# A change to a kernel

A Trainium2 kernel in raw Bass. Each change is traced through the code before it is run; then its result is given, and at the end why.

## The inputs

From the reference program:

~~~python
kernel_name = 'mk_recurrent_d1_jaxref_r4_e008f3'
_drawn_inputs = setup_inputs
def setup_inputs(seed: int=0):
    np.random.seed(seed)
    _w = jnp.asarray
    def _L0_attn_setup():
        import jax, jax.numpy as jnp
        import numpy as np
        D_MODEL = 256
        N_STATE = 256
        def _ssm_scan(A, B_x):
            a = jnp.broadcast_to(A, B_x.shape)
            def combine(c1, c2):
                a1, b1 = c1
                a2, b2 = c2
                return (a1 * a2, a2 * b1 + b2)
            _, h = jax.lax.associative_scan(combine, (a, B_x), axis=1)
            return h
        key = jax.random.key(seed)
        k_x, k_A, k_Bw, k_Bb, k_Cw, k_Cb = jax.random.split(key, 6)
        x = jax.random.normal(k_x, (8, 512, D_MODEL), dtype=jnp.float32)
        log_A = jax.random.normal(k_A, (N_STATE,), dtype=jnp.float32) * 0.1 - 1.0
        bnd_B = 1.0 / np.sqrt(D_MODEL)
        B_w = jax.random.uniform(k_Bw, (N_STATE, D_MODEL), minval=-bnd_B, maxval=bnd_B, dtype=jnp.float32)
        B_b = jax.random.uniform(k_Bb, (N_STATE,), minval=-bnd_B, maxval=bnd_B, dtype=jnp.float32)
        bnd_C = 1.0 / np.sqrt(N_STATE)
        C_w = jax.random.uniform(k_Cw, (D_MODEL, N_STATE), minval=-bnd_C, maxval=bnd_C, dtype=jnp.float32)
        C_b = jax.random.uniform(k_Cb, (D_MODEL,), minval=-bnd_C, maxval=bnd_C, dtype=jnp.float32)
        return {'x': x, 'log_A': log_A, 'B_w': B_w, 'B_b': B_b, 'C_w': C_w, 'C_b': C_b}
    _L0_attn_in = _L0_attn_setup()
    def _L0_ffn_setup():
        import jax, jax.numpy as jnp
        import numpy as np
        B, S, H, I, E, TOP_K = (1, 512, 256, 512, 8, 2)
        key = jax.random.key(seed)
        ks = jax.random.split(key, 6)
        x = jax.random.normal(ks[0], (B, S, H), dtype=jnp.float32)
        Wr = jax.random.normal(ks[1], (H, E), dtype=jnp.float32) * (1.0 / np.sqrt(H))
        br = jnp.zeros((E,), dtype=jnp.float32)
        W1 = jax.random.normal(ks[2], (E, H, I), dtype=jnp.float32) * (1.0 / np.sqrt(H))
        W3 = jax.random.normal(ks[3], (E, H, I), dtype=jnp.float32) * (1.0 / np.sqrt(H))
        W2 = jax.random.normal(ks[4], (E, I, H), dtype=jnp.float32) * (1.0 / np.sqrt(I))
        return {'x': x, 'Wr': Wr, 'br': br, 'W1': W1, 'W3': W3, 'W2': W2}
    _L0_ffn_in = _L0_ffn_setup()
    _d = {'L0_attn_x': _L0_attn_in['x'], 'L0_attn_log_A': _L0_attn_in['log_A'], 'L0_attn_B_w': _L0_attn_in['B_w'], 'L0_attn_B_b': _L0_attn_in['B_b'], 'L0_attn_C_w': _L0_attn_in['C_w'], 'L0_attn_C_b': _L0_attn_in['C_b'], 'L0_ffn_Wr': _L0_ffn_in['Wr'], 'L0_ffn_br': _L0_ffn_in['br'], 'L0_ffn_W1': _L0_ffn_in['W1'], 'L0_ffn_W3': _L0_ffn_in['W3'], 'L0_ffn_W2': _L0_ffn_in['W2']}
    _x0 = _d['L0_attn_x']
    _d['L0_attn_x'] = jax.random.normal(jax.random.fold_in(jax.random.key(seed), 1), (8, 1024, 256), dtype=_x0.dtype)
    del _x0
    return _d
def setup_inputs(seed=0):
    import zlib
    import numpy as np
    out = dict(_drawn_inputs(seed))
    spreads = {'L0_ffn_br': (0.0, 0.293)}
    factors = {'L0_attn_log_A': 64.0, 'L0_attn_B_b': 8.0, 'L0_attn_C_b': 6.491}
    for name, (base, spread) in spreads.items():
        noise = np.random.default_rng([zlib.crc32(name.encode()), seed]).standard_normal(out[name].shape)
        drawn = base * np.exp(spread * noise) if base else spread * noise
        out[name] = jnp.asarray(drawn.astype(out[name].dtype))
    for name, factor in factors.items():
        out[name] = (out[name] * factor).astype(out[name].dtype)
    return out
~~~

## The kernel

This version passes the check below. Parts that the changes do not touch are left out, as marked.

~~~python
from contextlib import ExitStack, contextmanager
import concourse.bass as bass
from concourse import mybir
P = 128
BATCH, SEQ, D = 8, 1024, 256
E, I = 8, 512
N_STATE = 256
EPS = 1e-5
T = BATCH * SEQ
TILES = T // P
CT = 4
CHUNKS = TILES // CT
CW = CT * P
KD = D // P
KI = I // P
KN = N_STATE // P
TW = 2 * P
EXP_TILES = 2 * T // TW + E - 1
SLOT_TILES = EXP_TILES * TW // P
SLOTS = SLOT_TILES * P
PAIRS = 2 * TILES
W_COLS = 2 * KD * I + KI * D
W3_AT, W2_AT = KD * I, 2 * KD * I
W_PARTS = ((0, KD * I), (W3_AT, KD * I), (W2_AT, KI * D))
LO_AT = W2_AT
LN_GROUPS = ((0, 2), (2, 4), (4, 8), (8, 12), (12, 14), (14, 16))
LN_GROUP = [n for n, (a, b) in enumerate(LN_GROUPS) for c in range(a, b)]
XN_HOME = CHUNKS - 2
# ... lines 29 to 39 stand in the diff
def loop(eng, start, end, step):
    with eng.Fori(0, (end - start) // step) as n:
        yield n * step + start
def build(nc, x, log_A, B_w, B_b, C_w, C_b, Wr, br, W1, W3, W2, out):
    f32, f32r, bf16, i32 = mybir.dt.float32, mybir.dt.float32r, mybir.dt.bfloat16, mybir.dt.int32
# ... lines 45 to 54 stand in the diff
            return where.enter_context(nc.sbuf_tensor(name, shape, dt))
        def sem(name):
            return ctx.enter_context(nc.semaphore(name))
# ... lines 58 to 69 stand in the diff
            xnT = sb("xnT", [P, CHUNKS, KD, CW], f32, head)
            scratch = sb("scratch", [P, 2 * CT * D], f32, head)
# ... lines 72 to 74 left out
            stats = sb("stats", [P, 4, CT, 6], f32, head)
            meanvar = sb("meanvar", [P, CHUNKS, CT, 2], f32, head)
            rstd = sb("rstd", [P, CHUNKS, CT], f32, head)
# ... lines 78 to 83 left out
        with ExitStack() as mid:
            raw = sb("raw", [P, W_COLS], f32, mid)
            W_sb = sb("W_sb", [P, 2 * W_COLS], f32r, mid)
            xg = sb("xg", [P, XG_RING, 2, D], f32, mid)
            xh = sb("xh", [P, KD * TW], f32r, mid)
            xl = sb("xl", [P, KD * TW], f32r, mid)
            hbuf = sb("hbuf", [P, KI * TW], f32, mid)
            hh = sb("hh", [P, 2, KI * TW], f32r, mid)
# ... lines 92 to 97 stand in the diff
            CwT = sb("CwT", [P, KN * D], f32, tail)
            Cb_rows = sb("Cb_rows", [P, 2 * D], f32r, tail)
# ... lines 100 to 111 stand in the diff
            at = cursor[0]
            cursor[0] += cols
            assert cursor[0] <= BATCH * KN * SEQ
            v = h_sb[:, at:at + cols]
            return v if dt == f32 else v.bitcast(dt)
        Bw_raw = xnT[:, CHUNKS - 1, 0, :].rearrange("p (k d) -> p k d", k=KN)
        root, newton = xnT[:, CHUNKS - 1, 1, 0:TILES], xnT[:, CHUNKS - 1, 1, TILES:3 * TILES]
        before = late(P)
        ones = late(P)
        iota_bf = late(SLOT_TILES // 2, bf16)
        iota_f = late(SLOT_TILES)
        token_val = late(2)
        rank_desc = late(E)
        slot = tab[3][:, 2 * SLOT_TILES:2 * SLOT_TILES + PAIRS]
        slot_lo, slot_hi = late(PAIRS), late(PAIRS)
        m1, m2 = late(TILES), late(TILES)
        key = tab[3][:, 512 - TILES:512]
        total, tiles_of, ends, starts, base = late(E), late(E), late(E), late(E), late(E)
        total_i = late(E, i32)
        edge, edge_lo, edge_hi = late(4), late(4), late(4)
        edge_i, edge_part = late(4, i32), late(4, i32)
        logitsT = h_sb[:, cursor[0]:cursor[0] + 2 * CW]
        L_ring = late(OH_RING * P // 2, bf16).rearrange("p (r c) -> p r c", r=OH_RING)
        R_ring = late(OH_RING * SLOT_TILES // 2, bf16).rearrange("p (r c) -> p r c", r=OH_RING)
        wide = [tab[1 + n // 3][:, (n % 3) * SLOT_TILES:(n % 3 + 1) * SLOT_TILES] for n in range(8)]
        hist, cum, val, t0, t1, t2 = wide[0], wide[1], wide[2], wide[3], wide[4], wide[5]
# ... lines 138 to 140 left out
        bank = [ctx.enter_context(nc.psum_tensor(f"bank{n}", [P, 512], f32)) for n in range(8)]
# ... lines 142 to 144 left out
        ps_gate, ps_up, ps_xT, ps_y = (bank[0], bank[1]), (bank[2], bank[3]), bank[4], (bank[5], bank[7])
        x_loaded = [sem(f"x_loaded{c}") for c in range(CHUNKS)]
        small_loaded = sem("small_loaded")
        bw_loaded = sem("bw_loaded")
        xn_stored = [sem(f"xn_stored{b}") for b in range(BATCH)]
        consts_ready = sem("consts_ready")
        pool_step = sem("pool_step")
        A_ready = sem("A_ready")
        BwT_psum, BwT_ready = sem("BwT_psum"), sem("BwT_ready")
        stats_ready, meanvar_ready, root_ready, rstd_ready = sem("stats_ready"), sem("meanvar_ready"), sem("root_ready"), sem("rstd_ready")
        xn_dve_ready, xn_pool_ready, xn_act_ready = sem("xn_dve_ready"), sem("xn_pool_ready"), sem("xn_act_ready")
        xnT_psum, xnT_ready, router_done = sem("xnT_psum"), sem("xnT_ready"), sem("router_done")
# ... lines 157 to 163 stand in the diff
        tiles_ready = sem("tiles_ready")
        bx_psum, bx_ready = sem("bx_psum"), sem("bx_ready")
        raw_loaded = [sem(f"raw_loaded{n}") for n in (1, 3, 2)]
        w_high = [sem(f"w_high{n}") for n in (1, 3, 2)]
        w_low = [sem(f"w_low{n}") for n in (1, 3, 2)]
        xg_loaded = [sem(f"xg_loaded{q}") for q in range(XG_RING)]
        xT_psum, xh_ready, xl_ready = sem("xT_psum"), sem("xh_ready"), sem("xl_ready")
# ... lines 171 to 183 stand in the diff
        def wait_apart(eng, semaphore, value):
            eng.wait_ge(semaphore, value)
            eng.sem_inc(waits_passed, 1)
        def w_part(n, low):
            at, cols = W_PARTS[n]
            if n == 2:
                return W_sb[:, 2 * at:2 * (at + cols)].rearrange("p (k s d) -> p k s d", k=KI, s=2)[:, :, low, :]
            return W_sb[:, low * LO_AT + at:low * LO_AT + at + cols]
        def raw_part(n):
            at, cols = W_PARTS[n]
# ... lines 194 to 196 left out
        def _(eng):
# ... lines 198 to 201 left out
            for c in range(CHUNKS):
                eng.dma_start(x_sb[:, c * CT:(c + 1) * CT, :], x_v[:, c * CT:(c + 1) * CT, :]).then_inc(x_loaded[c], 16)
            for c in range(CHUNKS):
                wait_xn(c)
# ... lines 206 to 211 stand in the diff
                    if e:
# ... lines 213 to 247 stand in the diff
            def link(ins):
                done[0] += 1
                ins.then_inc(pool_step, 1)
                eng.wait_ge(pool_step, done[0])
# ... lines 252 to 256 left out
            eng.memset(Wr_q[:, :, :], 0.0)
            eng.iota(iota_bf, [[1, SLOT_TILES]], base=0, channel_multiplier=0, allow_small_or_imprecise_dtypes=True)
            eng.iota(iota_f, [[1, SLOT_TILES]], base=0, channel_multiplier=0, allow_small_or_imprecise_dtypes=True)
            eng.iota(token_val, [[P, 2]], base=1, channel_multiplier=1, allow_small_or_imprecise_dtypes=True)
            eng.iota(minus_val[:, :], [[0, 1]], base=-1 - P, channel_multiplier=-1, allow_small_or_imprecise_dtypes=True)
            eng.iota(rank_desc, [[-1, E]], base=E, channel_multiplier=0, allow_small_or_imprecise_dtypes=True)
            done[0] += 2
            eng.wait_ge(pool_step, done[0])
            eng.affine_select(out=ident[:, :], in_=ident[:, :], compare_op=ALU.not_equal, fill=1.0, base=0,
                              pattern=[[-1, P]], channel_multiplier=1)
            eng.affine_select(out=before, in_=before, compare_op=ALU.is_gt, fill=0.0, base=0,
                              pattern=[[1, P]], channel_multiplier=-1).then_inc(consts_ready, 1)
            for c in range(CHUNKS):
                wait_apart(eng, rstd_ready, LN_GROUP[c] + 1)
                for t in POOL_TILES:
# ... lines 272 to 277 stand in the diff
            for table, part, test in ((tile_expert, pool_t, ALU.is_ge), (tile_first, pool_v, ALU.is_equal)):
                link(eng.tensor_scalar(part, tile_no, starts[:, 1:2], None, test))
                for e in range(2, E):
# ... lines 281 to 309 stand in the diff
            eng.dma_start(Wr_sb[:, :, :], Wr.rearrange("(k p) e -> p k e", p=P)).then_inc(small_loaded, 16)
            eng.dma_start(A_sb[:, :], log_A.rearrange("(m p) -> p m", p=P), allow_slow_non_contiguous=True).then_inc(small_loaded, 16)
            eng.dma_start(Bb_sb[:, :], B_b.rearrange("(m p) -> p m", p=P), allow_slow_non_contiguous=True).then_inc(small_loaded, 16)
            eng.dma_start(br_sb[:, :], br.rearrange("(a e) -> a e", a=1).broadcast_to([P, E])).then_inc(small_loaded, 16)
            def keep_xnT(c):
                eng.wait_ge(xnT_psum, c + 1)
                for k in range(KD):
                    last = eng.activation(xnT[:, c, k, :], bank[c % 2 * 2 + k][:, :], ACT.Copy)
                last.then_inc(xnT_ready, 1)
            def keep_logits(g):
# ... lines 320 to 322 left out
                eng.activation(logitsT[:, g % 2 * CW:(g % 2 + 1) * CW], ps_logitsT[:, :], ACT.Copy).then_inc(logitsT_ready, 1)
# ... lines 324 to 328 left out
            def scale_xn(c):
                eng.wait_ge(rstd_ready, LN_GROUP[c] + 1)
                for t in ACT_TILES:
                    last = eng.activation(xn_of(c)[:, t, :], x_sb[:, c * CT + t, :], ACT.Identity,
                                          scale=rstd[:, c, t:t + 1], bias=shift[:, c, t:t + 1])
# ... lines 334 to 337 left out
            eng.activation(BwT[:, :, :], bank[5][:, :].rearrange("p (k n) -> p k n", k=KD), ACT.Copy).then_inc(BwT_ready, 1)
            eng.wait_ge(small_loaded, 64)
            eng.activation(Wr_q[:, :, 0:E], Wr_sb[:, :, :], ACT.Copy).then_inc(Wr_ready, 1)
# ... lines 341 to 350 left out
            def keep_bx(c0, q, m):
                eng.wait_ge(bx_psum, 2 * (c0 + q) + m + 1)
                if isinstance(c0, int) and q == m == 0 and c0 < XN_HOME:
                    eng.wait_ge(xn_stored[c0 // 2], 32)
                eng.activation(h_half(c0, q)[:, m, :], bank[2 * q + m][:, :], ACT.Identity,
                               bias=Bb_sb[:, m:m + 1]).then_inc(bx_ready, 1)
            for c in range(BX_BEFORE):
# ... lines 358 to 364 stand in the diff
                r, n = ACT_PAIRS[k] % OH_RING, s * BX_PAIRS + ACT_PAIRS[k]
                eng.wait_ge(onehot_used, n + 1)
                for v, value in ((0, slot_lo), (1, slot_hi)):
                    last = eng.activation(distance[:, v, :], iota_bf, ACT.Abs, bias=value[:, bass.ds(n, 1)], scale=-1.0)
                last.then_inc(near_ready, 1)
                eng.wait_ge(near_ready, s * len(ACT_PAIRS) + k + 1)
                eng.activation(L_ring[:, r, :], distance[:, 0, 0:P], ACT.Relu, bias=token_val[:, 1:2], scale=minus_val[:, :])
                eng.activation(R_ring[:, r, :], distance[:, 1, :], ACT.Relu, bias=ones[:, 0:1], scale=-1.0).then_inc(onehot_act_ready, 1)
# ... lines 373 to 385 left out
            def high(n):
                eng.activation(w_part(n, 0), raw_part(n), ACT.Copy).then_inc(w_high[n], 1)
            def is_first(i):
                return eng.value_load(tile_first[0:1, bass.ds(i, 1)], min_val=0, max_val=1)
            def high_if(first, i, n):
                with eng.If(first > 0):
                    e = eng.value_load(tile_expert[0:1, bass.ds(i, 1)], min_val=1, max_val=E - 1)
                    eng.wait_ge(raw_loaded[n], e * 16 + 16)
                    high(n)
# ... lines 395 to 400 stand in the diff
            eng.wait_ge(tables_ready, 1)
            eng.wait_ge(tiles_ready, 2)
            for q in range(2):
                for m in range(KN):
                    keep_bx(CHUNKS - 2, q, m)
            def x_high(i):
                eng.wait_ge(xT_psum, i + 1)
                eng.activation(xh[:, :], ps_xT[:, :], ACT.Copy).then_inc(xh_ready, 1)
            def silu(i, n):
                if not isinstance(i, int) or i:
                    eng.wait_ge(hl_ready, 2 * i + (n - 1))
                eng.wait_ge(gate_psum, 2 * i + (n + 1))
                eng.activation(hbuf[:, n * 512:(n + 1) * 512], ps_gate[n][:, :], ACT.Silu).then_inc(silu_ready, 1)
# ... lines 414 to 422 stand in the diff
                eng.wait_ge(rows_cleared, 1)
                for n in range(2):
                    eng.activation(Cb_rows[0:1, n * D:(n + 1) * D], Cb_raw[0:1, :], ACT.Copy).then_inc(Cb_ready, 1)
                eng.wait_ge(CwT_psum, 1)
                eng.activation(CwT[:, :], bank[6][:, :], ACT.Copy).then_inc(CwT_ready, 1)
            def expert_step(i, r, y=True, gate=True, xT=True):
                if y:
                    first = is_first(i)
                if xT:
# ... lines 432 to 438 stand in the diff
                    return
                for n in range(2):
# ... lines 441 to 453 left out
            with loop(eng, 3, EXP_TILES - 2, 2) as i0:
                for n in range(2):
                    expert_step(i0 + n, (n + 1) % 2)
            last = EXP_TILES - 1
# ... lines 458 to 474 stand in the diff
            def link(ins, between=lambda: None):
                done[0] += 1
                ins.then_inc(dve_step, 1)
                between()
                eng.wait_ge(dve_step, done[0])
# ... lines 480 to 489 left out
            def invert_root(n, a, b, between):
                mean, var = meanvar[:, a:b, :, 0], meanvar[:, a:b, :, 1]
                r0, t0, t1 = (v[:, at + a * CT:at + b * CT].rearrange("p (c t) -> p c t", t=CT)
# ... lines 493 to 499 left out
                eng.scalar_tensor_tensor(out=shift[:, a:b, :], in0=mean, scalar=-1.0, in1=r, op0=ALU.mult, op1=ALU.mult).then_inc(rstd_ready, 1)
# ... lines 501 to 527 left out
            eng.wait_ge(xnT_psum, CHUNKS)
# ... lines 529 to 544 left out
            eng.tensor_tensor(m2, m2, m1, ALU.subtract).then_inc(top2_ready, 1)
# ... lines 546 to 560 left out
            eng.tensor_tensor(T1, T1, T3, ALU.mult).then_inc(slots_ready, 1)
            link(eng.tensor_tensor(T2, T2, T3, ALU.mult))
            by_choice = slot.rearrange("p (j k) -> p j k", k=2)
            eng.tensor_reduce(by_choice[:, :, 0], T1, AX.X, ALU.add)
            link(eng.tensor_reduce(by_choice[:, :, 1], T2, AX.X, ALU.add))
            def halves(value, value_i, part, lo, hi):
                link(eng.tensor_copy(value_i, value))
                link(eng.tensor_single_scalar(part, value_i, P - 1, ALU.bitwise_and))
                link(eng.tensor_copy(lo, part))
# ... lines 570 to 578 stand in the diff
            def one_hots(r, lo, hi, v, sem_ready):
                if v is None:
                    eng.tensor_scalar(L_ring[:, r, :], iota_bf[:, 0:P], lo, None, ALU.is_equal)
                else:
                    eng.tensor_scalar(L_ring[:, r, :], iota_bf[:, 0:P], lo, v, ALU.is_equal, ALU.mult)
# ... lines 584 to 589 stand in the diff
            link(eng.tensor_tensor_scan(t0, ones[:, 0:1].broadcast_to([P, SLOT_TILES]), ps_cum[:, SLOT_TILES:2 * SLOT_TILES], 0.0, ALU.mult, ALU.add))
            link(eng.tensor_tensor(t0, t0, ps_cum[:, SLOT_TILES:2 * SLOT_TILES], ALU.subtract))
            link(eng.tensor_tensor(cum, t0, ps_cum[:, 0:SLOT_TILES], ALU.add))
            with eng.Fori(0, PAIRS // BX_PAIRS) as s:
                for at in range(BX_PAIRS):
                    if at not in ACT_PAIRS:
                        n, r = s * BX_PAIRS + at, at % OH_RING
                        eng.wait_ge(onehot_used, n + 1)
                        one_hots(r, slot_lo[:, bass.ds(n, 1)], slot_hi[:, bass.ds(n, 1)], token_val[:, r % 2:r % 2 + 1], onehot_ready)
# ... lines 599 to 604 stand in the diff
            link(eng.tensor_single_scalar(t1_i, t0_i, 7, ALU.logical_shift_right))
            link(eng.tensor_copy(t1, t1_i))
# ... lines 607 to 617 stand in the diff
                return eng.value_load(tile_first[0:1, bass.ds(i, 1)], min_val=0, max_val=1)
            def low_if(first, i, n):
                with eng.If(first > 0):
                    e = eng.value_load(tile_expert[0:1, bass.ds(i, 1)], min_val=1, max_val=E - 1)
# ... lines 622 to 626 left out
            def mul_up(i, n):
# ... lines 628 to 630 left out
                eng.tensor_tensor(half, half, ps_up[n][:, :], ALU.mult).then_inc(h_ready, 1)
# ... lines 632 to 635 left out
            def add_y(i, r, stored):
                for t in range(2):
# ... lines 638 to 644 stand in the diff
                    add_y(i - 1, 1 - r, stored)
# ... lines 646 to 668 left out
            eng.wait_ge(bx_ready, 2 * CHUNKS)
            def step_and_scan(i0, n, **how):
                expert_step(i0 + n, n % 2, **how)
                h_b = h_sb[:, bass.ds(i0 * (KN * SEQ // 4), KN * SEQ)]
                at = n * CW
                if n % 2:
                    eng.wait_ge(scan_done, i0 + n)
                eng.tensor_tensor_scan(h_b[:, at:at + CW], A_sb[:, n // 2:n // 2 + 1].broadcast_to([P, CW]),
                                       h_b[:, at:at + CW], h_b[:, at - 1:at] if n % 2 else 0.0,
                                       ALU.mult, ALU.add).then_inc(scan_done, 1)
# ... lines 679 to 689 left out
            eng.memset(pick[:, :].bitcast(f32), 0.0).then_inc(dve_step, 1)
            eng.memset(Cb_rows[:, :].bitcast(f32), 0.0).then_inc(rows_cleared, 1)
            done[0] += 1
            eng.wait_ge(dve_step, done[0])
            for row in CB_ROWS:
                eng.memset(pick[row:row + 1, :].bitcast(f32), 1.0).then_inc(Cb_ready, 1)
# ... lines 696 to 698 left out
            eng.wait_ge(rows_cleared, 1)
# ... lines 700 to 741 stand in the diff
            eng.wait_ge(bw_loaded, 16)
            for k in range(KD):
                for n in range(KN):
                    last = eng.transpose(bank[5][:, (k * KN + n) * P:(k * KN + n + 1) * P], Bw_raw[:, n, k * P:(k + 1) * P], ident[:, :])
# ... lines 746 to 765 left out
            def transpose_logits(g):
                eng.wait_ge(logitsT_ready, g + 1)
                for t in range(CT):
                    at = g % 2 * CW + t * P
# ... lines 770 to 783 left out
            def make_bx(c, q, reused, between=lambda n: None):
                for m in range(KN):
# ... lines 786 to 792 left out
                    last.then_inc(bx_psum, 1)
# ... lines 794 to 804 left out
            last.then_inc(edges_psum, 1)
            for c in range(5, 7):
                make_bx(c, c % 2, True)
            eng.wait_ge(edges_ready, 4)
# ... lines 809 to 814 left out
            eng.matmul(ps_cum[:, SLOT_TILES:2 * SLOT_TILES], ones, hist, start=True, stop=True).then_inc(cum_psum, 1)
            eng.matmul(ps_val[:, 0:SLOT_TILES], zero_bf[:, 0:P], zero_bf[:, :], start=True, stop=False).then_inc(onehot_used, OH_RING)
            make_bx(7, 1, True)
            def invert(s, at):
# ... lines 819 to 821 left out
                else:
                    eng.wait_ge(onehot_ready, s * (BX_PAIRS - len(ACT_PAIRS)) + at - by_act + 1)
# ... lines 824 to 831 left out
            eng.matmul(ps_val[:, 0:SLOT_TILES], zero_bf[:, 0:P], zero_bf[:, :], start=False, stop=True).then_inc(table_psum, 1)
# ... lines 833 to 838 left out
            def product(o, w_at, done):
                for m in range(KI):
                    part = o[m // 2][:, m % 2 * TW:(m % 2 + 1) * TW]
                    for k in range(KD):
                        at = w_at + k * I + m * P
# ... lines 844 to 860 left out
            def down(i, r, first=False, last=False):
# ... lines 862 to 866 left out
                if not first:
                    eng.wait_ge(y_ready, i)
                for t in range(2):
                    for k in range(KI):
                        at = 2 * (W2_AT + k * D)
                        h_h, h_l = (h[:, r, k * TW + t * P:k * TW + (t + 1) * P] for h in (hh, hl))
                        eng.matmul(ps_y[t][:, :], h_h, W_sb[:, at:at + 2 * D], start=k == 0, stop=False)
                        last = eng.matmul(ps_y[t][:, 0:D], h_l, W_sb[:, at:at + D], start=False, stop=k == KI - 1)
                last.then_inc(tile_done, 1)
            def transpose_C():
                eng.wait_ge(c_loaded, 48)
                for m in range(KN):
                    for k in range(KD):
                        last = eng.transpose(bank[6][:, m * D + k * P:m * D + (k + 1) * P], Cw_raw[:, k, m * P:(m + 1) * P], ident[:, :])
                last.then_inc(CwT_psum, 1)
            transpose_x(0, 32)
            eng.wait_ge(bx_ready, 2 * CHUNKS)
# ... lines 884 to 890 left out
            with loop(eng, 1, EXP_TILES - 2, XG_RING) as i0:
                for n in range(XG_RING):
# ... lines 893 to 895 left out
                    transpose_x((n + 3) % XG_RING, i0 * 8 - 8 + (32 if n == 0 else 64))
                    down(i, (n + 1) % 2)
            gate(EXP_TILES - 1)
            up(EXP_TILES - 1)
            down(EXP_TILES - 2, 1)
            transpose_C()
            down(EXP_TILES - 1, 0, last=True)
# ... lines 903 to 922 stand in the diff
    import numpy as np
# ... lines 924 to 930 left out
        args.append(nc.dram_tensor(name, a.shape, mybir.dt.from_np(a.dtype), kind="ExternalInput").ap())
# ... lines 932 to 934 left out
~~~

## The check

Each version is built for the chip and then run in the instruction-level simulator with its race detector on. The run must end, and the outputs must be finite and agree with the reference within bounds. A version can fail by a data race, a semaphore race, a deadlock, NaN or inf, wrong values, a read of memory that it has not written, or a refusal by the build. The simulator fills memory that was never written with NaN and refuses most reads of bytes that still belong to an earlier tile. The race detector takes semaphore waits and drains, with what follows from them, as order. Queue order serves between TensorE's matmuls and transposes, except in the row-tile case below; on another engine it does not order a compute instruction's write after an earlier compute instruction's read, whatever the distance. It also counts as data races, when nothing orders them, two engines on one PSUM bank and 32-partition quadrant, reads included; two matmuls from different row tiles of one tiling mode into one bank and quadrant; and two Pool instructions in which different Q7 cores both read or both write the same 16 partitions, the cores being counted from each operand's start partition. A wait on an engine's compute instruction covers its earlier compute instructions. Most reads of SBUF or PSUM bytes last written under another tensor's name are refused, padding included.

## Change 1, to the kernel above

~~~diff
--- before.py
+++ after.py
@@ -29,11 +29,11 @@
 DVE_TILES, POOL_TILES, ACT_TILES = (0,), (1,), (2, 3)
 Q = 32
 LOWEST = -3.0e38
-SKIP = float(1 << 20)
-XG_RING, Y_RING, OH_RING, YY_RING = 4, 2, 8, 4
+XG_RING, Y_RING, OH_RING = 4, 2, 8
 CB_ROWS = (0, 32)
-STORE_LAG = 2
+S_BANKS = ((0, 1), (2, 3), (4, 6), (5, 7))
 BX_BEFORE = 8
+ZERO_PARTS = 4
 BX_PAIRS = PAIRS // (CHUNKS - BX_BEFORE)
 ACT_PAIRS = (5, 13)
 @contextmanager
@@ -45,10 +45,11 @@
     ALU, ACT, AX = mybir.AluOpType, mybir.ActivationFunctionType, mybir.AxisListType
     x_v = x.rearrange("b (j p) d -> p (b j) d", p=P)
     out_v = out.rearrange("b (j p) d -> p (b j) d", p=P)
-    xn_rows = nc.dram_tensor("xn_rows", [T, D], f32).ap()
-    xn_v = xn_rows.rearrange("(j p) d -> p j d", p=P)
-    y_rows = nc.dram_tensor("y_rows", [2 * T, D], f32).ap()
-    y_v = y_rows.rearrange("(k j p) d -> p k j d", p=P, k=2)
+    xn_rows = nc.dram_tensor("xn_rows", [T + TW, D], f32).ap()
+    xn_v = xn_rows[0:T, :].rearrange("(j p) d -> p j d", p=P)
+    y_rows = nc.dram_tensor("y_rows", [T + TW, D], f32).ap()
+    y_v = y_rows[0:T, :].rearrange("(j p) d -> p j d", p=P)
+    w_rows = nc.dram_tensor("w_rows", [P * 2 * TILES, 1], f32).ap()
     ctx = ExitStack()
     with ctx:
         def sb(name, shape, dt, where=ctx):
@@ -58,12 +59,11 @@
         x_sb = sb("x_sb", [P, TILES, D], f32)
         h_sb = sb("h_sb", [P, BATCH * KN * SEQ], f32)
         ident = sb("ident", [P, P], f32)
-        gather_idx = sb("gather_idx", [P, SLOT_TILES], i32)
-        scatter_idx = sb("scatter_idx", [P, SLOT_TILES], i32)
+        token_idx = sb("token_idx", [P, SLOT_TILES], i32)
+        weight_idx = sb("weight_idx", [P, SLOT_TILES], i32)
         tile_expert = sb("tile_expert", [P, EXP_TILES], i32)
         tile_first = sb("tile_first", [P, EXP_TILES], i32)
-        ratio = sb("ratio", [P, TILES], f32)
-        weight1 = sb("weight1", [P, TILES], f32)
+        weights = sb("weights", [P, 2, TILES], f32)
         A_sb = sb("A_sb", [P, KN], f32)
         Bb_sb = sb("Bb_sb", [P, KN], f32)
         with ExitStack() as head:
@@ -92,6 +92,7 @@
             hl = sb("hl", [P, 2, KI * TW], f32r, mid)
             y_sb = sb("y_sb", [P, Y_RING, 2, D], f32, mid)
             y_low = sb("y_low", [P, 2, D], f32, mid)
+            w_slot = sb("w_slot", [P, Y_RING, 2], f32, mid)
         with ExitStack() as tail:
             Cw_raw = sb("Cw_raw", [P, KD, N_STATE], f32, tail)
             Cb_raw = sb("Cb_raw", [P, D], f32, tail)
@@ -100,12 +101,12 @@
             Cb_hi = sb("Cb_hi", [P, D], f32r, tail)
             pick = sb("pick", [P, P], f32r, tail)
             pad_to_weights = sb("pad_to_weights", [P, W_COLS - 2 * KN * D - 4 * D - P], f32, tail)
-            yy = sb("yy", [P, YY_RING, 2, CT, D], f32, tail)
-            g_sb = sb("g_sb", [P, YY_RING, CT, D], f32, tail)
+            yy = sb("yy", [P, CHUNKS, CT * D], f32, tail)
         del pad_to_weights
         def xn_of(c):
             part = h_sb[:, c * CT * D:(c + 1) * CT * D] if c < XN_HOME else scratch[:, (c - XN_HOME) * CT * D:(c - XN_HOME + 1) * CT * D]
             return part.rearrange("p (t d) -> p t d", t=CT)
+        zeros = xnT[:, 3, 0, 0:D]
         tab = [scratch[:, n * 512:(n + 1) * 512] for n in range(4)]
         cursor = [(BATCH - 1) * KN * SEQ]
         def late(cols, dt=f32):
@@ -157,7 +158,9 @@
         Wr_ready, logitsT_ready, logits_psum = sem("Wr_ready"), sem("logitsT_ready"), sem("logits_psum")
         dve_step, waits_passed = sem("dve_step"), sem("waits_passed")
         top2_ready, rank_psum, slots_ready = sem("top2_ready"), sem("rank_psum"), sem("slots_ready")
-        ratio_ready, edges_psum, edges_ready = sem("ratio_ready"), sem("edges_psum"), sem("edges_ready")
+        ratio_ready, weights_ready, w_stored = sem("ratio_ready"), sem("weights_ready"), sem("w_stored")
+        zeros_ready, rows_zeroed, trash_ready = sem("zeros_ready"), sem("rows_zeroed"), sem("trash_ready")
+        edges_psum, edges_ready = sem("edges_psum"), sem("edges_ready")
         hist_psum, hist_ready, cum_psum, cum_used = sem("hist_psum"), sem("hist_ready"), sem("cum_psum"), sem("cum_used")
         onehot_act_ready, near_ready = sem("onehot_act_ready"), sem("near_ready")
         onehot_ready, onehot_used, table_psum, tables_ready = sem("onehot_ready"), sem("onehot_used"), sem("table_psum"), sem("tables_ready")
@@ -171,13 +174,14 @@
         gate_psum, up_psum, silu_ready, h_ready = sem("gate_psum"), sem("up_psum"), sem("silu_ready"), sem("h_ready")
         hh_ready, hl_ready = sem("hh_ready"), sem("hl_ready")
         tile_done, y_low_ready, y_ready = sem("tile_done"), sem("y_low_ready"), sem("y_ready")
+        w_loaded = [sem(f"w_loaded{q}") for q in range(Y_RING)]
         y_stored = [sem(f"y_stored{q}") for q in range(Y_RING)]
         scan_done = sem("scan_done")
         c_loaded, rows_cleared, CwT_psum = sem("c_loaded"), sem("rows_cleared"), sem("CwT_psum")
         CwT_ready, Cb_hi_ready, Cb_ready = sem("CwT_ready"), sem("Cb_hi_ready"), sem("Cb_ready")
-        y_loaded = [sem(f"y_loaded{q}") for q in range(YY_RING)]
+        y_loaded = [sem(f"y_loaded{c}") for c in range(CHUNKS)]
         s_psum = sem("s_psum")
-        f_ready, g_ready, u_ready, out_ready = sem("f_ready"), sem("g_ready"), sem("u_ready"), sem("out_ready")
+        g_ready, u_ready, out_ready = sem("g_ready"), sem("u_ready"), sem("out_ready")
         out_stored = sem("out_stored")
         def h_half(g0, q):
             return h_sb[:, bass.ds(g0 * SEQ, KN * SEQ)].rearrange("p (m s) -> p m s", m=KN)[:, :, q * CW:(q + 1) * CW]
@@ -206,6 +210,13 @@
                 eng.dma_start(xn_v[:, c * CT:(c + 1) * CT, :], xn_of(c)).then_inc(xn_stored[c // 2], 16)
             W_v = (W1.rearrange("e (k p) i -> p e k i", p=P), W3.rearrange("e (k p) i -> p e k i", p=P),
                    W2.rearrange("e (k p) d -> p e k d", p=P))
+            def zero_rows():
+                eng.wait_ge(zeros_ready, 1)
+                for n in range(ZERO_PARTS):
+                    j = TILES // ZERO_PARTS
+                    eng.dma_start(y_v[:, n * j:(n + 1) * j, :], zeros.unsqueeze(1).broadcast_to([P, j, D])).then_inc(rows_zeroed, 16)
+                for rows in (xn_rows, y_rows):
+                    eng.dma_start(rows[T:T + TW, :].rearrange("(t p) d -> p t d", p=P), zeros.unsqueeze(1).broadcast_to([P, 2, D])).then_inc(rows_zeroed, 16)
             eng.wait_ge(bx_psum, 2 * 3)
             for e in range(E):
                 for n, (at, cols) in enumerate(W_PARTS):
@@ -213,35 +224,28 @@
                         eng.wait_ge(w_low[n], e)
                     k = W_v[n].shape[2]
                     eng.dma_start(raw[:, at:at + cols].rearrange("p (k i) -> p k i", k=k), W_v[n][:, e, :, :]).then_inc(raw_loaded[n], 16)
+                if e == 0:
+                    zero_rows()
+                    eng.wait_ge(weights_ready, 1)
+                    eng.dma_start(w_rows.rearrange("(p n) a -> p (n a)", p=P), weights[:, :, :].rearrange("p k j -> p (k j)")).then_inc(w_stored, 16)
             for n in range(3):
                 eng.wait_ge(w_low[n], E)
             eng.dma_start(Cw_raw[:, :, :], C_w.rearrange("(k p) n -> p k n", p=P)).then_inc(c_loaded, 16)
             for row in CB_ROWS:
                 eng.dma_start(Cb_raw[row:row + 1, :], C_b.rearrange("(a n) -> a n", a=1)).then_inc(c_loaded, 16)
-            def load_y(g, q):
-                for k in range(2):
-                    eng.dma_start(yy[:, q, k, :, :], y_v[:, k, bass.ds(g * CT, CT), :]).then_inc(y_loaded[q], 16)
-            def store_out(g):
-                eng.wait_ge(out_ready, g + 1)
-                eng.dma_start(out_v[:, bass.ds(g * CT, CT), :], x_sb[:, bass.ds(g * CT, CT), :]).then_inc(out_stored, 16)
             eng.wait_ge(tile_done, EXP_TILES)
             for q in range(Y_RING):
                 eng.wait_ge(y_stored[q], 32 * len(range(q, EXP_TILES, Y_RING)))
-            for q in range(YY_RING):
-                load_y(q, q)
-            def refill(g0, q, store=True):
-                eng.wait_ge(f_ready, g0 + q + 1)
-                load_y(g0 + q + YY_RING, q)
-                if store:
-                    store_out(g0 + q - STORE_LAG)
-            for q in range(YY_RING):
-                refill(0, q, store=q >= STORE_LAG)
-            with loop(eng, YY_RING, CHUNKS - YY_RING, YY_RING) as g0:
-                for q in range(YY_RING):
-                    refill(g0, q)
-            for g in range(CHUNKS - YY_RING - STORE_LAG, CHUNKS):
-                store_out(g)
-            eng.wait_ge(out_stored, 16 * CHUNKS)
+            for c in range(CHUNKS):
+                eng.dma_start(yy[:, c, :].rearrange("p (t d) -> p t d", t=CT), y_v[:, c * CT:(c + 1) * CT, :]).then_inc(y_loaded[c], 16)
+            for c in range(CHUNKS - 1):
+                eng.wait_ge(out_ready, 2 * c + 2)
+                eng.dma_start(out_v[:, c * CT:(c + 1) * CT, :], x_sb[:, c * CT:(c + 1) * CT, :]).then_inc(out_stored, 16)
+            for n in range(2):
+                at = (CHUNKS - 1) * CT + n * CT // 2
+                eng.wait_ge(out_ready, 2 * CHUNKS - 1 + n)
+                eng.dma_start(out_v[:, at:at + CT // 2, :], x_sb[:, at:at + CT // 2, :]).then_inc(out_stored, 16)
+            eng.wait_ge(out_stored, 16 * (CHUNKS + 1))
         @block.gpsimd
         def _(eng):
             done = [0]
@@ -272,6 +276,8 @@
                     last = eng.tensor_scalar(xn_of(c)[:, t, :], x_sb[:, c * CT + t, :], meanvar[:, c, t, 0:1], rstd[:, c, t:t + 1],
                                              ALU.subtract, ALU.mult)
                 last.then_inc(xn_pool_ready, 1)
+            eng.wait_ge(bx_psum, 2 * 4)
+            eng.memset(zeros, 0.0).then_inc(zeros_ready, 1)
             eng.wait_ge(slots_ready, 1)
             eng.wait_ge(edges_psum, 1)
             tile_no = iota_f[:, 0:EXP_TILES]
@@ -281,29 +287,45 @@
                     link(eng.tensor_scalar(pool_u, tile_no, starts[:, e:e + 1], None, test))
                     link(eng.tensor_tensor(part, part, pool_u, ALU.add))
                 eng.tensor_copy(table[:, :], part).then_inc(tiles_ready, 1)
+            eng.wait_ge(cum_psum, 1)
+            eng.iota(hist, [[0, EXP_TILES], [P, 2]], base=T, channel_multiplier=1, allow_small_or_imprecise_dtypes=True).then_inc(trash_ready, 1)
             def gather(i):
                 for t in range(2):
                     eng.indirect_dma_start(out=xg[:, i % XG_RING, t, :], out_offset=None, in_=xn_rows,
-                                           in_offset=bass.IndirectOffsetOnAxis(ap=gather_idx[:, 2 * i + t:2 * i + t + 1], axis=0))\
+                                           in_offset=bass.IndirectOffsetOnAxis(ap=token_idx[:, 2 * i + t:2 * i + t + 1], axis=0))\
                        .then_inc(xg_loaded[i % XG_RING], 16)
+            def gather_weights(i):
+                for t in range(2):
+                    eng.indirect_dma_start(out=w_slot[:, i % Y_RING, t:t + 1], out_offset=None, in_=w_rows,
+                                           in_offset=bass.IndirectOffsetOnAxis(ap=weight_idx[:, 2 * i + t:2 * i + t + 1], axis=0))\
+                       .then_inc(w_loaded[i % Y_RING], 16)
             def scatter(i):
                 wait_apart(eng, y_ready, i + 1)
+                if i:
+                    eng.wait_ge(y_stored[(i - 1) % Y_RING], 32 * ((i - 1) // Y_RING + 1))
                 for t in range(2):
                     eng.indirect_dma_start(out=y_rows,
-                                           out_offset=bass.IndirectOffsetOnAxis(ap=scatter_idx[:, 2 * i + t:2 * i + t + 1], axis=0),
-                                           in_=y_sb[:, i % Y_RING, t, :], in_offset=None, bounds_check=2 * T - 1, oob_is_err=False)\
+                                           out_offset=bass.IndirectOffsetOnAxis(ap=token_idx[:, 2 * i + t:2 * i + t + 1], axis=0),
+                                           in_=y_sb[:, i % Y_RING, t, :], in_offset=None, bounds_check=T + TW - 1, oob_is_err=True,
+                                           compute_op=ALU.add)\
                        .then_inc(y_stored[i % Y_RING], 16)
             eng.wait_ge(tables_ready, 1)
             for b in range(BATCH):
                 eng.wait_ge(xn_stored[b], 32)
+            eng.wait_ge(rows_zeroed, 16 * (ZERO_PARTS + 2))
             eng.wait_ge(bx_psum, 2 * CHUNKS)
             for i in range(XG_RING):
                 gather(i)
+            eng.wait_ge(w_stored, 16)
+            for i in range(Y_RING):
+                gather_weights(i)
             for i in range(EXP_TILES):
                 if i + XG_RING < EXP_TILES:
                     wait_apart(eng, xT_psum, i + 1)
                     gather(i + XG_RING)
                 scatter(i)
+                if i + Y_RING < EXP_TILES:
+                    gather_weights(i + Y_RING)
         @block.scalar
         def _(eng):
             eng.dma_start(Bw_raw, B_w.rearrange("(k p) d -> p k d", p=P)).then_inc(bw_loaded, 16)
@@ -358,7 +380,7 @@
                 if c == 3:
                     eng.activation(A_sb[:, :], A_sb[:, :], ACT.Sigmoid).then_inc(A_ready, 1)
                     eng.wait_ge(top2_ready, 1)
-                    eng.activation(ratio[:, :], m2, ACT.Exp).then_inc(ratio_ready, 1)
+                    eng.activation(weights[:, 1, :], m2, ACT.Exp).then_inc(ratio_ready, 1)
                 for m in range(KN):
                     keep_bx(c // 2 * 2, c % 2, m)
             def one_hots(s, k):
@@ -395,6 +417,7 @@
             for q in range(2):
                 one_hots_and_bx(CHUNKS - 2, q, keep=False)
             eng.wait_ge(bx_psum, 2 * 9)
+            eng.wait_ge(rows_zeroed, 16 * (ZERO_PARTS + 2))
             for n in range(3):
                 eng.wait_ge(raw_loaded[n], 16)
                 high(n)
@@ -414,9 +437,10 @@
             def h_high(i, r, n):
                 eng.wait_ge(h_ready, 2 * i + (n + 1))
                 eng.activation(hh[:, r, n * 512:(n + 1) * 512], hbuf[:, n * 512:(n + 1) * 512], ACT.Copy).then_inc(hh_ready, 1)
-            def keep_y_low():
+            def keep_y_low(i, r):
+                eng.wait_ge(w_loaded[r], i * 16 + (32 - 16 * r))
                 for t in range(2):
-                    eng.activation(y_low[:, t, :], ps_y[t][:, D:2 * D], ACT.Copy).then_inc(y_low_ready, 1)
+                    eng.activation(y_low[:, t, :], ps_y[t][:, D:2 * D], ACT.Identity, scale=w_slot[:, r, t:t + 1]).then_inc(y_low_ready, 1)
             def keep_C():
                 eng.wait_ge(c_loaded, 48)
                 eng.activation(Cb_hi[CB_ROWS[1]:CB_ROWS[1] + 1, :], Cb_raw[CB_ROWS[1]:CB_ROWS[1] + 1, :], ACT.Copy).then_inc(Cb_hi_ready, 1)
@@ -432,7 +456,7 @@
                     first_next = is_first(i + 2)
                 if y:
                     eng.wait_ge(tile_done, i)
-                    keep_y_low()
+                    keep_y_low(i - 1, 1 - r)
                     high_if(first, i, 2)
                 if not gate:
                     keep_C()
@@ -458,17 +482,10 @@
             expert_step(last - 1, 1, xT=False)
             expert_step(last, 0, gate=False, xT=False)
             eng.wait_ge(tile_done, EXP_TILES)
-            keep_y_low()
-            def gate_silu(g0, q):
-                g = g0 + q
-                eng.wait_ge(f_ready, g + 1)
-                for t in range(CT):
-                    last = eng.activation(g_sb[:, q, t, :], g_sb[:, q, t, :], ACT.Silu,
-                                          scale=weight1[:, bass.ds(g * CT + t, 1)])
-                last.then_inc(g_ready, 1)
-            with loop(eng, 0, CHUNKS, YY_RING) as g0:
-                for q in range(YY_RING):
-                    gate_silu(g0, q)
+            keep_y_low(last, 0)
+            for c in range(CHUNKS):
+                eng.wait_ge(y_loaded[c], 16)
+                eng.activation(yy[:, c, :], yy[:, c, :], ACT.Silu).then_inc(g_ready, 1)
         @block.vector
         def _(eng):
             done = [0]
@@ -570,9 +587,6 @@
                 link(eng.tensor_single_scalar(part, value_i, 7, ALU.logical_shift_right))
                 link(eng.tensor_copy(hi, part))
             halves(slot, slot_i, part_i, slot_lo, slot_hi)
-            eng.wait_ge(ratio_ready, 1)
-            link(eng.tensor_scalar(weight1[:, :], ratio[:, :], 1.0, None, ALU.add))
-            link(eng.reciprocal(weight1[:, :], weight1[:, :]))
             eng.wait_ge(edges_psum, 1)
             link(eng.tensor_copy(edge, ps_edges[:, :].rearrange("p (g c) -> p g c", g=4)[:, :, 0]))
             halves(edge, edge_i, edge_part, edge_lo, edge_hi)
@@ -584,6 +598,11 @@
                 eng.tensor_scalar(R_ring[:, r, :], iota_bf, hi, None, ALU.is_equal).then_inc(sem_ready, 1)
             for g in range(4):
                 one_hots(g, edge_lo[:, g:g + 1], edge_hi[:, g:g + 1], None, edges_ready)
+            w1, w2 = weights[:, 0, :], weights[:, 1, :]
+            eng.wait_ge(ratio_ready, 1)
+            link(eng.tensor_scalar(w1, w2, 1.0, None, ALU.add))
+            link(eng.reciprocal(w1, w1))
+            eng.tensor_tensor(w2, w2, w1, ALU.mult).then_inc(weights_ready, 1)
             eng.wait_ge(hist_psum, 1)
             eng.tensor_copy(hist, ps_hist[:, 0:SLOT_TILES]).then_inc(hist_ready, 1)
             eng.wait_ge(cum_psum, 1)
@@ -599,6 +618,8 @@
             eng.wait_ge(table_psum, 1)
             link(eng.tensor_copy(val, ps_val[:, 0:SLOT_TILES]))
             link(eng.tensor_scalar(t0_i, val, -1.0, 0.0, ALU.add, ALU.max))
+            eng.wait_ge(trash_ready, 1)
+            eng.scalar_tensor_tensor(out=hist, in0=val, scalar=1.0, in1=hist, op0=ALU.is_lt, op1=ALU.mult)
             eng.tensor_scalar(val, val, 1.0, None, ALU.is_ge)
             link(eng.tensor_single_scalar(t1_i, t0_i, P - 1, ALU.bitwise_and))
             link(eng.tensor_copy(t0, t1_i))
@@ -607,11 +628,11 @@
             link(eng.tensor_copy(t0_i, cum))
             link(eng.tensor_single_scalar(t1_i, t0_i, TILES - 1, ALU.bitwise_and))
             link(eng.tensor_copy(t2, t1_i))
-            link(eng.scalar_tensor_tensor(out=t0, in0=t2, scalar=float(P), in1=t0, op0=ALU.mult, op1=ALU.add))
-            eng.tensor_tensor(gather_idx[:, :], t0, val, ALU.mult)
-            link(eng.scalar_tensor_tensor(out=t0, in0=t1, scalar=float(T), in1=t0, op0=ALU.mult, op1=ALU.add))
-            link(eng.scalar_tensor_tensor(out=t0, in0=t0, scalar=-SKIP, in1=val, op0=ALU.add, op1=ALU.mult))
-            eng.tensor_scalar(scatter_idx[:, :], t0, SKIP, None, ALU.add).then_inc(tables_ready, 1)
+            eng.scalar_tensor_tensor(out=cum, in0=t2, scalar=float(P), in1=t0, op0=ALU.mult, op1=ALU.add)
+            link(eng.scalar_tensor_tensor(out=t0, in0=t0, scalar=float(2 * TILES), in1=t2, op0=ALU.mult, op1=ALU.add))
+            link(eng.tensor_tensor(val, cum, val, ALU.mult))
+            eng.tensor_tensor(token_idx[:, :], val, hist, ALU.add)
+            eng.scalar_tensor_tensor(out=weight_idx[:, :], in0=t1, scalar=float(TILES), in1=t0, op0=ALU.mult, op1=ALU.add).then_inc(tables_ready, 1)
             def low(n):
                 eng.tensor_tensor(w_part(n, 1), raw_part(n), w_part(n, 0).bitcast(f32), ALU.subtract).then_inc(w_low[n], 1)
             def is_first(i):
@@ -638,7 +659,8 @@
                     eng.wait_ge(y_low_ready, 2 * i + (t + 1))
                     if stored is not None and t == 0:
                         eng.wait_ge(y_stored[r], stored)
-                    last = eng.tensor_tensor(y_sb[:, r, t, :], ps_y[t][:, 0:D], y_low[:, t, :], ALU.add)
+                    last = eng.scalar_tensor_tensor(out=y_sb[:, r, t, :], in0=ps_y[t][:, 0:D], scalar=w_slot[:, r, t:t + 1],
+                                                    in1=y_low[:, t, :], op0=ALU.mult, op1=ALU.add)
                 last.then_inc(y_ready, 1)
             def expert_step(i, r, stored=None, w2=True, gate=True, xT=True):
                 if w2:
@@ -700,42 +722,23 @@
             eng.wait_ge(Cb_hi_ready, 1)
             for n in range(2):
                 eng.tensor_tensor(Cb_rows[low, n * D:(n + 1) * D], Cb_raw[low, :], Cb_hi[low, :].bitcast(f32), ALU.subtract).then_inc(Cb_ready, 1)
-            def mix(g0, q, reused=True):
-                eng.wait_ge(y_loaded[q], 8 * g0 + 32)
-                if reused:
-                    eng.wait_ge(out_ready, g0 + (q + 1 - YY_RING))
-                for t in range(CT):
-                    last = eng.scalar_tensor_tensor(out=g_sb[:, q, t, :], in0=yy[:, q, 1, t, :],
-                                                    scalar=ratio[:, bass.ds((g0 + q) * CT + t, 1)], in1=yy[:, q, 0, t, :],
-                                                    op0=ALU.mult, op1=ALU.add)
-                last.then_inc(f_ready, 1)
-            def apply(g0, q):
-                eng.wait_ge(g_ready, g0 + q + 1)
-                eng.wait_ge(s_psum, g0 + q + 1)
-                for n in range(2):
-                    two = g_sb[:, q, 2 * n:2 * n + 2, :]
-                    last = eng.tensor_tensor(two, two, bank[q % 2 * 2 + n][:, :].rearrange("p (t d) -> p t d", t=2), ALU.mult)
-                last.then_inc(u_ready, 1)
-            def add_x(g0, q):
-                eng.wait_ge(u_ready, g0 + q + 1)
-                x_g = x_sb[:, bass.ds((g0 + q) * CT, CT), :]
-                eng.tensor_tensor(x_g, g_sb[:, q, :, :], x_g, ALU.add).then_inc(out_ready, 1)
-            def back(g0, q, by):
-                return (g0, q - by) if q >= by else (g0 - YY_RING, q - by + YY_RING)
-            for q in range(YY_RING):
-                mix(0, q, reused=False)
-                if q >= 1:
-                    apply(0, q - 1)
-                if q >= 2:
-                    add_x(0, q - 2)
-            with loop(eng, YY_RING, CHUNKS, YY_RING) as g0:
-                for q in range(YY_RING):
-                    mix(g0, q)
-                    apply(*back(g0, q, 1))
-                    add_x(*back(g0, q, 2))
-            apply(CHUNKS - YY_RING, YY_RING - 1)
-            add_x(CHUNKS - YY_RING, YY_RING - 2)
-            add_x(CHUNKS - YY_RING, YY_RING - 1)
+            def apply(c):
+                eng.wait_ge(g_ready, c + 1)
+                for n, b in enumerate(S_BANKS[c % len(S_BANKS)]):
+                    two = yy[:, c, n * 512:(n + 1) * 512]
+                    eng.wait_ge(s_psum, 2 * c + n + 1)
+                    eng.tensor_tensor(two, two, bank[b][:, :], ALU.mult).then_inc(u_ready, 1)
+            def add_x(c, n):
+                eng.wait_ge(u_ready, 2 * c + n + 1)
+                x_g = x_sb[:, c * CT + n * CT // 2:c * CT + (n + 1) * CT // 2, :].rearrange("p t d -> p (t d)")
+                eng.tensor_tensor(x_g, yy[:, c, n * 512:(n + 1) * 512], x_g, ALU.add).then_inc(out_ready, 1)
+            for c in range(CHUNKS):
+                apply(c)
+                if c:
+                    for n in range(2):
+                        add_x(c - 1, n)
+            for n in range(2):
+                add_x(CHUNKS - 1, n)
         @block.tensor
         def _(eng):
             eng.wait_ge(consts_ready, 1)
@@ -903,20 +906,21 @@
             eng.wait_ge(scan_done, 4 * BATCH)
             eng.wait_ge(CwT_ready, 1)
             eng.wait_ge(Cb_ready, 6)
-            def states_out(g0, q):
-                h_g = h_half(g0, q)
-                for n in range(2):
-                    eng.matmul(bank[2 * (q % 2) + n][:, :], pick[:, :], Cb_rows[:, :], start=True, stop=False)
+            def states_out(c):
+                h_g = h_half(c // 2 * 2, c % 2)
+                for n, b in enumerate(S_BANKS[c % len(S_BANKS)]):
+                    if c >= len(S_BANKS):
+                        eng.wait_ge(u_ready, 2 * (c - len(S_BANKS)) + n + 1)
+                    eng.matmul(bank[b][:, :], pick[:, :], Cb_rows[:, :], start=True, stop=False)
                     for t in range(2 * n, 2 * n + 2):
-                        o = bank[2 * (q % 2) + n][:, (t % 2) * D:(t % 2 + 1) * D]
+                        o = bank[b][:, (t % 2) * D:(t % 2 + 1) * D]
                         for m in range(KN):
                             last = eng.matmul(o, h_g[:, m, t * P:(t + 1) * P], CwT[:, m * D:(m + 1) * D],
                                               start=False, stop=t % 2 == 1 and m == KN - 1)
-                last.then_inc(s_psum, 1)
-            for g in range(CHUNKS):
-                if g >= 2:
-                    eng.wait_ge(u_ready, g - 1)
-                states_out(g // 2 * 2, g % 2)
+                    last.then_inc(s_psum, 1)
+            eng.wait_ge(y_ready, EXP_TILES)
+            for c in range(CHUNKS):
+                states_out(c)
 _INS = ["L0_attn_x", "L0_attn_log_A", "L0_attn_B_w", "L0_attn_B_b", "L0_attn_C_w", "L0_attn_C_b",
         "L0_ffn_Wr", "L0_ffn_br", "L0_ffn_W1", "L0_ffn_W3", "L0_ffn_W2"]
 def kernel(**inputs):
~~~

### Trace

1. The hunks in order.
   - Constants: SKIP, YY_RING and STORE_LAG go; S_BANKS and ZERO_PARTS come.
   - DRAM: `xn_rows` and `y_rows` become [T+TW, D]; `w_rows` is new.
   - SBUF: `token_idx`, `weight_idx`, `weights` and `w_slot`; `yy` grows to [P,16,1024]; `g_sb` goes; `zeros` aliases `xnT[:, 3, 0, 0:D]`.
   - Semaphores: weights_ready, w_stored, zeros_ready, rows_zeroed, trash_ready, w_loaded[2] and y_loaded[16]; f_ready goes.
   - SP: zeroing, weight store, straight-line tail.
   - Pool: memset of zeros, trash iota, weight gathers, accumulating scatter.
   - ACT: Exp into weights, a rows_zeroed wait, scaled `keep_y_low`, whole-chunk Silu.
   - DVE: weight arithmetic, index arithmetic, scaled `add_y`, new `apply`/`add_x`.
   - PE: `states_out` over S_BANKS behind a y_ready wait.

2. Space. Base tensors: 65536+65536+512+1136+568+512+16 = 133816 B. Mid: raw 12288, W_sb 24576, xg 8192, xh and xl 4096, hbuf 4096, hh and hl 16384, y_sb 4096, y_low 2048, w_slot 16, in all 75792. Tail: 2048+1024+2048+2048+1024+512+3584 = 12288, plus yy 65536 = 77824. Base plus tail is 211640 B. The Trainium skill gives about 208 KiB usable, so about 1,200 B remain. Rounding the small tensors costs about 100 B. Part of head is left out, but head does not grow.

3. Do the zeros survive until they are read? xnT opens head and raw opens mid, so they share a start. Zeros occupy bytes 12288 to 13312, just past raw and on W_sb columns 0 to 255. Raw loads therefore miss them. The W_sb writer there is ACT `high(0)`, which now follows `eng.wait_ge(rows_zeroed, 16 * (ZERO_PARTS + 2))`. That is 96, and the DMAs are 4 + 2, each 16. The memset waits `bx_psum, 2 * 4`, so PE has finished chunk 3 of xnT. The name is xnT at both write and read.

4. Can the SP queue lock? Raw loads for e = 0 go first, then zeros_ready, then weights_ready. Pool's memset needs only bx_psum 8, and PE issues chunks 5 to 7 after edges_psum, for which Pool already waited. DVE's weights_ready needs ratio_ready from ACT at c == 3, which needs top2_ready, incremented earlier by DVE. Neither depends on later SP work. No cycle.

5. Trash indices. `iota(hist, [[0, EXP_TILES], [P, 2]], base=T, channel_multiplier=1)` gives T + p + 128t over 71*2 = 142 columns. Hist was written by DVE and read by PE; cum_psum comes from PE's `ones, hist` product, so both precede Pool. DVE waits trash_ready before using it. The scratch bytes later become hl, whose writes follow ACT work that follows tables_ready.

6. DVE index chain. `out=hist, in0=val` is unlinked, then val is rewritten in place; likewise `out=cum` reads t0, then t0 is rewritten in place. Does either count as a write after an unordered read? In the version that passes, `gather_idx` reads t0 unlinked and the next instruction is `out=t0, ..., in1=t0`. That is the same shape: reader, then an instruction that itself reads and writes the operand, with equal element patterns. That run with the detector on was clean, which is evidence about this exact form; the stated rule would forbid it, so some doubt stays. Other hazards: cum's earlier reader is linked, hist is rewritten in place once, and val and t0 are linked before their next readers.

7. Index values. t0 is p, t1 the choice k, t2 the token tile j. token = 128j + p, and weight = 128p + j + 64k. The store `(p n) a -> p (n a)` with weights `p (k j)` puts weight (p,k,j) at 128p + 64k + j, so they agree. Padding has val = 0, giving token T+p+128t and weight index j, within 16384. Padding rows of xn are zero, so they add zeros.

8. Accumulating scatter. The Trainium skill warns that duplicates within one DMA lose additions, and that accumulates overlapping in time do too. One tile holds one expert; a token picks an expert once, and trash rows differ by p and t, so the two DMAs of a tile have disjoint rows. Across tiles, `y_stored[(i - 1) % Y_RING], 32 * ((i - 1) // Y_RING + 1)`: i = 1 gives slot 0 at 32; i = 2 slot 1 at 32; i = 3 slot 0 at 64; i = 70 slot 1 at 32*35. Each is the full count of the preceding tile. y_rows is zeroed first and Pool waits 96. Accumulate issues from Pool, as the skill requires.

9. w_slot. Wait `i * 16 + (32 - 16 * r)`: i = 0 gives 32, i = 1 gives 32, i = 2 and 3 give 64, i = 70 gives 1152 = 36 tiles * 32. In the loop, i0 = 3, n = 0 has r = 1, hence `keep_y_low(2, 0)`; the end calls give (68,0), (69,1), (70,0). DVE's read follows y_low_ready, hence the load. Refill i + 2 follows scatter(i), which waited y_ready i + 1, so both readers are done. Initial gathers wait w_stored and do not depend on the loop. Bytes shared with head belonged to finished work: Pool waits tables_ready, itself behind trash_ready and the table matmuls.

10. Scaled reads. ACT Identity takes PSUM in and a [P,1] scale. DVE takes one PSUM tensor, a [P,1] SBUF scalar and an SBUF tensor. Both are legal, and banks 5 and 7 keep the ACT-before-DVE order through y_low_ready.

11. Tail loads. SP waits tile_done 71 and all y_stored counts (36*32, 35*32) before yy is written over W_sb through w_slot. PE, ACT and DVE readers of those bytes all precede the last y_ready, hence the last scatter.

12. PE output. `y_ready, EXP_TILES` covers banks 0 to 5 and 7; CwT_ready covers bank 6. For c = 4, n = 0 the wait is u_ready 1, apply(0)'s first half; c = 15, n = 1 waits 24 = 2*11+2, the matching reader. s_psum 2c+n+1 is one per bank. Other-bank accesses do not collide.

13. DVE and SP end. add_x waits u_ready 2c+n+1. out_ready runs to 32; SP waits 2c+2 up to 30, then 31 and 32. Stores number 15 + 2, and 16*17 = 272 matches. Silu of w1*y1 + w2*y2 equals the earlier Silu(w1*(y1 + ratio*y2)).

14. Weighing: no certain fault appears. The riskiest new access is the accumulate into y_rows, closed by the y_stored wait of the preceding tile; the in-place DVE reuse of val and t0 is second, supported by the same form in the passing run. A pass is forecast, with residual risk in builder acceptance of the iota pattern.

Verdict before the run: it passes the check (chance of passing: 77 in 100).

### Result

The version passed the check.

## Why change 1 passed

A near version failed with a data race:

~~~text
RaceCondition: Single-core race (core 0)
READ(y_rows) without proper synchronization with prior op WRITE(y_rows) that updates y_stored1 to 144, but this READ only waited on y_stored1 >= 128. Both are SDMA packets (numbered per (queue, engine) ring, over the whole run, in the order their producers registered them): prior is packet #68 on SWDGE queue 0 (qPoolDynamic) engine 15; current is packet #69 on SWDGE queue 0 (qPoolDynamic) engine 15: same ring (engine 15), but no packet from #68 up to (not including) #69 carries DMB, and a bit on the later packet itself orders nothing before it. Remedy: DMB on the earlier packet (or one between [cut]
[cut]
~~~

From that version to this one (the hunks that bear on the fault; 8 others are left out):

~~~diff
--- before.py
+++ after.py
@@ -47,7 +46,7 @@
     x_v = x.rearrange("b (j p) d -> p (b j) d", p=P)
     out_v = out.rearrange("b (j p) d -> p (b j) d", p=P)
-    xn_rows = nc.dram_tensor("xn_rows", [T + P, D], f32).ap()
+    xn_rows = nc.dram_tensor("xn_rows", [T + TW, D], f32).ap()
     xn_v = xn_rows[0:T, :].rearrange("(j p) d -> p j d", p=P)
-    y_rows = nc.dram_tensor("y_rows", [T + P, D], f32).ap()
+    y_rows = nc.dram_tensor("y_rows", [T + TW, D], f32).ap()
     y_v = y_rows[0:T, :].rearrange("(j p) d -> p j d", p=P)
     w_rows = nc.dram_tensor("w_rows", [P * 2 * TILES, 1], f32).ap()
@@ -126,5 +124,4 @@
         token_val = late(2)
         rank_desc = late(E)
-        trash_row = late(1)
         slot = tab[3][:, 2 * SLOT_TILES:2 * SLOT_TILES + PAIRS]
         slot_lo, slot_hi = late(PAIRS), late(PAIRS)
@@ -163,5 +160,5 @@
         top2_ready, rank_psum, slots_ready = sem("top2_ready"), sem("rank_psum"), sem("slots_ready")
         ratio_ready, weights_ready, w_stored = sem("ratio_ready"), sem("weights_ready"), sem("w_stored")
-        zeros_ready, rows_zeroed = sem("zeros_ready"), sem("rows_zeroed")
+        zeros_ready, rows_zeroed, trash_ready = sem("zeros_ready"), sem("rows_zeroed"), sem("trash_ready")
         edges_psum, edges_ready = sem("edges_psum"), sem("edges_ready")
         hist_psum, hist_ready, cum_psum, cum_used = sem("hist_psum"), sem("hist_ready"), sem("cum_psum"), sem("cum_used")
@@ -221,5 +217,5 @@
                     eng.dma_start(y_v[:, n * j:(n + 1) * j, :], zeros.unsqueeze(1).broadcast_to([P, j, D])).then_inc(rows_zeroed, 16)
                 for rows in (xn_rows, y_rows):
-                    eng.dma_start(rows[T:T + P, :], zeros).then_inc(rows_zeroed, 16)
+                    eng.dma_start(rows[T:T + TW, :].rearrange("(t p) d -> p t d", p=P), zeros.unsqueeze(1).broadcast_to([P, 2, D])).then_inc(rows_zeroed, 16)
             eng.wait_ge(bx_psum, 2 * 3)
             for e in range(E):
@@ -270,5 +264,4 @@
             eng.iota(token_val, [[P, 2]], base=1, channel_multiplier=1, allow_small_or_imprecise_dtypes=True)
             eng.iota(minus_val[:, :], [[0, 1]], base=-1 - P, channel_multiplier=-1, allow_small_or_imprecise_dtypes=True)
-            eng.iota(trash_row, [[0, 1]], base=T, channel_multiplier=1, allow_small_or_imprecise_dtypes=True)
             eng.iota(rank_desc, [[-1, E]], base=E, channel_multiplier=0, allow_small_or_imprecise_dtypes=True)
             done[0] += 2
@@ -295,4 +288,6 @@
                     link(eng.tensor_tensor(part, part, pool_u, ALU.add))
                 eng.tensor_copy(table[:, :], part).then_inc(tiles_ready, 1)
+            eng.wait_ge(cum_psum, 1)
+            eng.iota(hist, [[0, EXP_TILES], [P, 2]], base=T, channel_multiplier=1, allow_small_or_imprecise_dtypes=True).then_inc(trash_ready, 1)
             def gather(i):
                 for t in range(2):
@@ -312,5 +307,5 @@
                     eng.indirect_dma_start(out=y_rows,
                                            out_offset=bass.IndirectOffsetOnAxis(ap=token_idx[:, 2 * i + t:2 * i + t + 1], axis=0),
-                                           in_=y_sb[:, i % Y_RING, t, :], in_offset=None, bounds_check=T + P - 1, oob_is_err=True,
+                                           in_=y_sb[:, i % Y_RING, t, :], in_offset=None, bounds_check=T + TW - 1, oob_is_err=True,
                                            compute_op=ALU.add)\
                        .then_inc(y_stored[i % Y_RING], 16)
@@ -628,5 +619,6 @@
             link(eng.tensor_copy(val, ps_val[:, 0:SLOT_TILES]))
             link(eng.tensor_scalar(t0_i, val, -1.0, 0.0, ALU.add, ALU.max))
-            eng.tensor_scalar(hist, val, 1.0, trash_row, ALU.is_lt, ALU.mult)
+            eng.wait_ge(trash_ready, 1)
+            eng.scalar_tensor_tensor(out=hist, in0=val, scalar=1.0, in1=hist, op0=ALU.is_lt, op1=ALU.mult)
             eng.tensor_scalar(val, val, 1.0, None, ALU.is_ge)
             link(eng.tensor_single_scalar(t1_i, t0_i, P - 1, ALU.bitwise_and))
~~~

The easiest place to break is `scatter(i)`: its two accumulating DMAs, t = 0 and t = 1, run with no wait between them. The skill page on DMA says an accumulate reads its destination and writes it later, with nothing holding the bytes in between, so the two need disjoint rows.

Real tokens are distinct within one expert's tile. Padding is kept apart by `eng.iota(hist, [[0, EXP_TILES], [P, 2]], base=T, channel_multiplier=1)`, which gives T + p + 128t over `T + TW` rows.

The near version used `trash_row`, T + p for both halves. Where partition p was padding in both, both DMAs accumulated into one row. The message fits: tiles 1, 3, 5 and 7 bring `y_stored1` to 128, tile 9's first DMA raises it to 144, and the unordered READ is likely tile 9's second DMA. The 8 other hunks are not printed, so this rests on the printed ones.

Between tiles the order comes from `eng.wait_ge(y_stored[(i - 1) % Y_RING], 32 * ((i - 1) // Y_RING + 1))`. The rewritten `hist` is safe because Pool waits `cum_psum` before the iota and DVE waits `trash_ready` before reading it.

On a chip. No chip run of this version is shown, and a pass in the simulator leaves that open.

The trace in hindsight. The forecast was right. Step 8, resting on step 5's T + p + 128t, decided it: the two unwaited accumulates of one tile never share a row.

Step 4 is false in "for which Pool already waited": Pool's `eng.wait_ge(edges_psum, 1)` stands after the memset; the memset waits only `bx_psum` 8, and its no-cycle finding still holds.

The run settles step 6's doubt about in-place reuse of `val` and `t0` for the checker, and step 14's doubt about the iota pattern. It shows that step 2's layout fits, but not that rounding costs "about 100 B". Step 7's meanings of t0, t1 and t2, and its padding weight index, rest on left-out lines.

To carry over. When a scatter is changed to accumulate, check that DMAs issued without a completion wait between them name disjoint destination rows, padding rows included.
